# A change to a kernel

A Trainium2 kernel in raw Bass. Each change is traced through the code before it is run; then its result is given, and at the end why.

## The inputs

From the reference program:

~~~python
kernel_name = 'mk_sandwich_d1_jaxref_r4_343e3b'
_drawn_inputs = setup_inputs
def setup_inputs(seed: int=0):
    np.random.seed(seed)
    _w = jnp.asarray
    def _L0_attn_setup():
        import jax, jax.numpy as jnp
        import numpy as np
        H = 16
        G = 4
        THETA = 10000.0
        def _rope(x, cos, sin):
            x0 = x[..., ::2]
            x1 = x[..., 1::2]
            r0 = x0 * cos - x1 * sin
            r1 = x0 * sin + x1 * cos
            return jnp.stack([r0, r1], axis=-1).reshape(x.shape)
        key = jax.random.key(seed)
        ks = jax.random.split(key, 5)
        B, S, D = (2, 512, 256)
        return {'x': jax.random.normal(ks[0], (B, S, D), jnp.float32), 'Wq': jax.random.normal(ks[1], (D, D), jnp.float32) * 0.02, 'Wk': jax.random.normal(ks[2], (D, D // G), jnp.float32) * 0.02, 'Wv': jax.random.normal(ks[3], (D, D // G), jnp.float32) * 0.02, 'Wo': jax.random.normal(ks[4], (D, D), jnp.float32) * 0.02}
    _L0_attn_in = _L0_attn_setup()
    def _L0_ffn_setup():
        import jax, jax.numpy as jnp
        import numpy as np
        THRESH_FACTOR = 0.7
        def ternary_quantize(w):
            delta = THRESH_FACTOR * jnp.mean(jnp.abs(w))
            return jnp.where(w > delta, 1.0, jnp.where(w < -delta, -1.0, 0.0)).astype(w.dtype)
        key = jax.random.key(seed)
        k1, k2, k3 = jax.random.split(key, 3)
        B, S, D_IN, D_OUT = (8, 1024, 256, 256)
        inp = {'input': jax.random.normal(k1, (B, S, D_IN), dtype=jnp.float32), 'weight': jax.random.normal(k2, (D_OUT, D_IN), dtype=jnp.float32) * (1.0 / np.sqrt(D_IN)), 'alpha': jnp.ones((1,), dtype=jnp.float32), 'bias': jax.random.normal(k3, (D_OUT,), dtype=jnp.float32) * (1.0 / np.sqrt(D_IN))}
        return inp
    _L0_ffn_in = _L0_ffn_setup()
    _d = {'L0_attn_x': _L0_attn_in['x'], 'L0_attn_Wq': _L0_attn_in['Wq'], 'L0_attn_Wk': _L0_attn_in['Wk'], 'L0_attn_Wv': _L0_attn_in['Wv'], 'L0_attn_Wo': _L0_attn_in['Wo'], 'L0_ffn_weight': _L0_ffn_in['weight'], 'L0_ffn_alpha': _L0_ffn_in['alpha'], 'L0_ffn_bias': _L0_ffn_in['bias']}
    _x0 = _d['L0_attn_x']
    _d['L0_attn_x'] = jax.random.normal(jax.random.fold_in(jax.random.key(seed), 1), (8, 1024, 256), dtype=_x0.dtype)
    del _x0
    return _d
def setup_inputs(seed=0):
    import zlib
    import numpy as np
    out = dict(_drawn_inputs(seed))
    spreads = {}
    factors = {'L0_attn_Wq': 3.738, 'L0_attn_Wk': 3.697, 'L0_ffn_bias': 8.0}
    for name, (base, spread) in spreads.items():
        noise = np.random.default_rng([zlib.crc32(name.encode()), seed]).standard_normal(out[name].shape)
        drawn = base * np.exp(spread * noise) if base else spread * noise
        out[name] = jnp.asarray(drawn.astype(out[name].dtype))
    for name, factor in factors.items():
        out[name] = (out[name] * factor).astype(out[name].dtype)
    return out
~~~

## The kernel

This version passes the check below. Parts that the changes do not touch are left out, as marked.

~~~python
import concourse.bass as bass
from concourse import mybir
from contextlib import ExitStack
F32 = mybir.dt.float32
BF16 = mybir.dt.bfloat16
ALU = mybir.AluOpType
ACT = mybir.ActivationFunctionType
AX = mybir.AxisListType
P = 128
B, S, D = 8, 1024, 256
H, HKV = 16, 4
G = H // HKV
HD = D // H
NPAIR = HD // 2
HALF = S // 2
KT = S // P
ST = HALF // P
DT = D // P
EPS = 1e-5
THETA = 10000.0
SCALE = float(D) ** -0.5
THRESH = 0.7
QPARTS = (0, 0, 1, 1, 0, 2)
KPARTS = (0, 1, 0, 1, 2, 0)
NBLK = len(QPARTS)
KROWS = NBLK * HD
MROWS = 2
RING = 3
PSLOTS = 4
LAG = 2
STEPS = HKV * KT
LEAD = 12
TURN = (-LEAD) % KT + 1
LAST = B - 1
NGROUP = 2 * HKV
FOLD = 2 * G * HALF // P
VCOLS = 2 * HD
PRO = {11: [("XT", 0, 0), ("XT", 1, 0)], 12: [("XT", 0, 1), ("XT", 1, 1)],
       13: [("K",)], 17: [("Q", 0, 0)], 18: [("Q", 0, 1)], 20: [("V",)]}
PRO1 = {5: [("Q", 1, 0)], 6: [("Q", 1, 1)]}
PRO1_LEAD = {4 - LEAD: [("Q", 1, 0)], 5 - LEAD: [("Q", 1, 1)]}
EPI = {8: [("WO", 0)], 9: [("WO", 1)],
       19: [("HT", 0), ("HT", 1)], 23: [("FF", 0)], 24: [("FF", 1)]}
X_MOM, A_MOM = (0, 1, 2, 5, 6, 7, 8, 8), (9, 9, 10, 10)
Y_MOM, F_MOM = (13, 14, 15, 16), (26, 28, 29, 30)
INVERT, SCALED = {20: 0, 4: -1}, {25: 0, 7: -1}
X_NORM, A_NORM, Y_NORM, ACT_SPLIT, BIAS, F_NORM = 9, 11, 17, 20, 25, 31
K_ROT, Q_ROT, Q1_ROT = 15, 26, 7
K_SPLIT, Q_SPLIT, Q1_SPLIT = (17, 18, 20, 21), (5, 6, 6, 8, 8, 9), (18, 21, 23, 23, 24, 24)
Q_ROT0, Q_SPLIT0 = 23, (24, 25, 26, 27, 28, 29)
K_SWAP = 14
K_STAGE = 22
Q_LOAD = 10
ROT_OPS = (3, 6, 6)
ROT_ALL = sum(ROT_OPS)
SPLIT_OPS = (4, 6, 6)
SPLIT_ALL = sum(SPLIT_OPS)
SPLIT_ACT = 3 * DT
class Half:
    def __init__(self, b, qc, scores=True, maxima=STEPS, turned=range(1, HKV + 1), pro=None, pro1=None,
                 epi=None, base=0, first=0, steps=STEPS, load_x=None, flush=True):
        self.b, self.qc = b, qc
        self.scores = scores
        self.maxima = maxima
        self.turned = turned
        self.pro = pro
        self.pro1 = pro1
        self.epi = epi
        self.base = base
        self.first = first
        self.steps = range(first, steps)
        self.load_x = load_x
        self.flush = flush
        self.alone = not scores and not maxima
        self.very_first = scores and not flush
        self.group0 = b * NGROUP + qc * HKV
        self.pair0 = b * (NGROUP // 2) + qc * (HKV // 2)
        self.place = {}
        n = 0
        for s in self.steps:
            if scores:
                for j in range(G):
                    self.place["ST", s, j] = n
                    n += 1
            for job in self.jobs(s):
                self.place[job] = n
                n += 1
        self.count = n
    def turns(self, s):
        return s % KT == TURN and s // KT + 1 in self.turned
    def jobs(self, s):
        out = [("MT", s // KT)] if self.turns(s) else []
        if self.pro is not None:
            out += PRO.get(s, [])
        if self.pro1 is not None:
            out += (PRO1 if self.scores else PRO1_LEAD).get(s, [])
        if self.epi is not None:
            out += EPI.get(s, [])
        return out
    def done(self, *job):
        return self.base + self.place[job] + 1
def sandwich_kernel(nc, x, wq, wk, wv, wo, wf, alpha, bias, rope_q, rope_k, out):
    ctx = ExitStack()
    with ctx:
        def sb(name, shape, dt):
            return ctx.enter_context(nc.sbuf_tensor(name, shape, dt))
        def sem(name):
            return ctx.enter_context(nc.semaphore(name))
# ... lines 109 to 131 left out
        inv_dram = nc.dram_tensor("inv_sums_dram", (DT, 2 * G, HALF), F32, kind="Internal").ap()
        attnT = sb("attnT", [P, DT, HALF], F32)
        actT = sb("actT", [P, DT, HALF], F32)
        act_parts = sb("act_parts", [P, 3, DT, HALF], BF16)
        act = sb("act", [P, ST, D], F32)
        res = sb("res", [P, ST, D], F32)
# ... lines 138 to 155 left out
        def stats(name, n):
            return (sb(f"{name}_bn", [P, n, 6], F32), sb(f"{name}_mv", [P, n, 2], F32),
                    sb(f"{name}_nm", [P, n], F32), sb(f"{name}_ve", [P, n], F32),
                    sb(f"{name}_rs", [P, n], F32))
        st_x, st_a, st_y, st_f = stats("sx", KT), stats("sa", ST), stats("sy", ST), stats("sf", ST)
        ring = ctx.enter_context(nc.psum_tensor("ring", [P, RING, 512], F32))
        smax = ctx.enter_context(nc.psum_tensor("smax", [P, 2, 2, 512], F32))
        pv = ctx.enter_context(nc.psum_tensor("pv", [P, 512], F32))
        passed = sem("passed")
        proj_loaded = sem("proj_loaded")
        late_loaded = sem("late_loaded")
        consts = sem("consts")
        w_cols = sem("w_cols")
        w_prep = sem("w_prep")
        abs_done = sem("abs_done")
        x_loaded = sem("x_loaded")
        res_loaded = sem("res_loaded")
        ring_full = sem("ring_full")
        ring_read = sem("ring_read")
        max_full = sem("max_full")
        max_read = sem("max_read")
        max_split = sem("max_split")
        max_loaded = sem("max_loaded")
        pv_step = sem("pv_step")
        heads_read = sem("heads_read")
        heads_moved = sem("heads_moved")
        inverted = sem("inverted")
        inv_stored = sem("inv_stored")
        inv_spread = sem("inv_spread")
        v_ready = sem("v_ready")
        x_mom = sem("x_mom")
        a_mom = sem("a_mom")
        y_mom = sem("y_mom")
        f_mom = sem("f_mom")
        x_norm = sem("x_norm")
        a_norm = sem("a_norm")
        y_norm = sem("y_norm")
        f_norm = sem("f_norm")
        act_split = sem("act_split")
        biased = sem("biased")
        rot_step = sem("rot_step")
        parts_step = sem("parts_step")
        q_loaded = [sem("q_loaded0"), sem("q_loaded1")]
        k_swapped = sem("k_swapped")
        k_staged = sem("k_staged")
        k_loaded = [sem(f"k_loaded{g}") for g in range(HKV)]
        divided = sem("divided")
        stored = sem("stored")
        def schedule(half, eng, prepare=None):
            h = Half(0, 0, scores=False, maxima=0, turned=(), pro=0, flush=False)
            half(h)
            at = h.count
            if prepare:
                prepare(at)
            h = Half(0, 0, scores=False, turned=(0,), base=at, first=-LEAD, steps=0,
                     load_x=1, pro1=0, flush=False)
            half(h)
            at += h.count
            h = Half(0, 0, pro=1, base=at, flush=False)
            half(h)
            at += h.count
            n1 = Half(0, 1, pro1=0, epi=(0, 0)).count
            n0 = Half(0, 0, pro=0, epi=(0, 0)).count
            with eng.Fori(0, B - 2) as b:
                base = b * (n1 + n0) + at
                half(Half(b, 1, pro1=b + 1, epi=(b, 0), base=base, load_x=b + 2))
                half(Half(b + 1, 0, pro=b + 2, epi=(b, 1), base=base + n1))
            at += (B - 2) * (n1 + n0)
            h = Half(B - 2, 1, pro1=LAST, epi=(B - 2, 0), base=at)
            half(h)
            at += h.count
            h = Half(LAST, 0, epi=(B - 2, 1), base=at)
            half(h)
            at += h.count
            h = Half(LAST, 1, epi=(LAST, 0), maxima=STEPS - LEAD, turned=range(1, HKV), base=at)
            half(h)
            at += h.count
            h = Half(B, 0, scores=False, maxima=0, turned=(), epi=(B - 1, 1), base=at)
            half(h)
        def at_least(eng, s, value):
            if not isinstance(value, int) or value > 0:
                eng.wait_ge(s, value)
        def root(eng, st, n, mom, norm, nth):
            _, _, _, ve, rs = st
            eng.wait_ge(mom, (nth + 1) * (2 * n + 2))
            eng.tensor_tensor(rs[:, :], ve[:, :], m_half[:, 0:n], ALU.pow).then_inc(norm, 1)
        def normalise(eng, dst, src, st, n, norm, nth, per):
            _, _, nm, _, rs = st
            eng.wait_ge(norm, RAISED + nth * per + 1)
            eng.sem_inc(passed, 1)
            for t in range(n):
                eng.tensor_scalar(dst[:, t, :], src[:, t, :], nm[:, t:t + 1], rs[:, t:t + 1],
                                  ALU.add, ALU.mult).then_inc(norm, 1)
        def rotate_k(eng, h):
            own, other = rot_in[:, 0, 0, :], rot_in[:, 0, 1, :]
            eng.wait_ge(k_swapped, (h.pro + 1) * 4 * 16)
            at_least(eng, rot_step, h.pro * ROT_ALL)
            eng.tensor_tensor(rot_mul[:, 0, :], own, cs_k[:, 0, :], ALU.mult).then_inc(rot_step, 1)
            eng.tensor_tensor(rot_mul[:, 1, :], other, cs_k[:, 1, :], ALU.mult).then_inc(rot_step, 1)
            eng.wait_ge(rot_step, h.pro * ROT_ALL + 2)
            at_least(eng, parts_step, h.pro * SPLIT_ALL)
            eng.tensor_tensor(rot_out[:, 0, :], rot_mul[:, 0, :], rot_mul[:, 1, :],
                              ALU.add).then_inc(rot_step, 1)
        def rotate_q(eng, h, row, a):
            cs = cs_q[:, :, a * HALF:(a + 1) * HALF]
            even, odd = rot_in[:, 1, 0, :], rot_in[:, 1, 1, :]
            before = row * ROT_ALL + sum(ROT_OPS[:a + 1])
            eng.wait_ge(ring_read, h.done("Q", a, 1))
            eng.wait_ge(rot_step, before)
            eng.tensor_tensor(rot_mul[:, 0, :], even, cs[:, 0, :], ALU.mult).then_inc(rot_step, 1)
            eng.tensor_tensor(rot_mul[:, 1, :], odd, cs[:, 1, :], ALU.mult).then_inc(rot_step, 1)
            eng.tensor_tensor(rot_mul[:, 2, :], even, cs[:, 1, :], ALU.mult).then_inc(rot_step, 1)
            eng.tensor_tensor(rot_mul[:, 3, :], odd, cs[:, 0, :], ALU.mult).then_inc(rot_step, 1)
            eng.wait_ge(rot_step, before + 4)
            eng.wait_ge(parts_step, row * SPLIT_ALL + sum(SPLIT_OPS[:a + 1]))
            eng.tensor_tensor(rot_out[:, 0, :], rot_mul[:, 0, :], rot_mul[:, 1, :],
                              ALU.subtract).then_inc(rot_step, 1)
            eng.tensor_tensor(rot_out[:, 1, :], rot_mul[:, 2, :], rot_mul[:, 3, :],
                              ALU.add).then_inc(rot_step, 1)
        def norm_attention(eng, nth):
            normalise(eng, act, act, st_a, ST, a_norm, nth, ST + 2)
            eng.wait_ge(a_norm, RAISED + nth * (ST + 2) + ST + 1)
            eng.wait_ge(res_loaded, (nth + 1) * 16)
            eng.tensor_tensor(res[:, :, :], res[:, :, :], act[:, :, :], ALU.add).then_inc(a_norm, 1)
        def split_act(eng, h, nth):
            at = nth * SPLIT_ACT
            for dt in range(DT):
                src, dst = actT[:, dt, :], [act_parts[:, m, dt, :] for m in range(3)]
                eng.wait_ge(ring_read, h.done("HT", dt))
                eng.tensor_tensor(src, src, dst[0], ALU.subtract).then_inc(act_split, 1)
                eng.wait_ge(act_split, at + dt * 3 + 1)
                eng.sem_inc(passed, 1)
                eng.tensor_copy(dst[1], src).then_inc(act_split, 1)
                eng.wait_ge(act_split, at + dt * 3 + 2)
                eng.tensor_tensor(dst[2], src, dst[1], ALU.subtract).then_inc(act_split, 1)
        def add_bias(eng, h):
            eng.wait_ge(ring_read, h.done("FF", 1))
            for t in range(ST):
                eng.tensor_tensor(act[:, t, :], act[:, t, :], bias_sb[:, :], ALU.add).then_inc(biased, 1)
        def norm_forward(eng, nth):
            normalise(eng, act, act, st_f, ST, f_norm, nth, ST + 2)
            eng.wait_ge(f_norm, RAISED + nth * (ST + 2) + ST + 1)
            eng.tensor_tensor(res[:, :, :], res[:, :, :], act[:, :, :], ALU.add).then_inc(f_norm, 1)
        def scale_heads(eng, h, pair):
            eng.wait_ge(inv_spread, (h.pair0 + pair + 1) * 16)
            if pair < 0:
                eng.wait_ge(ring_full, h.base)
            elif h.epi is not None:
                eng.wait_ge(ring_full, h.done("WO", 1))
            eng.sem_inc(passed, 1)
            eng.tensor_tensor(attnT[:, pair % DT, :], pairs[:, pair % DT, :], inv_rows[:, pair % DT, :], ALU.mult)\
               .then_inc(divided, 1)
        def roots(eng, h, s):
            if h.pro is not None and s == X_NORM:
                root(eng, st_x, KT, x_mom, x_norm, h.pro)
            if h.epi is not None:
                nth = h.epi[0] * 2 + h.epi[1]
                for at, st, mom, norm in ((A_NORM, st_a, a_mom, a_norm), (Y_NORM, st_y, y_mom, y_norm),
                                          (F_NORM, st_f, f_mom, f_norm)):
                    if s == at:
                        root(eng, st, ST, mom, norm, nth)
        def between(eng, h, s):
            if s in SCALED and (h.scores if SCALED[s] >= 0 else h.flush):
                scale_heads(eng, h, SCALED[s])
            if h.pro is not None:
                if s == X_NORM:
                    normalise(eng, x_in, x_in, st_x, KT, x_norm, h.pro, KT + 1)
                if s == K_ROT:
                    rotate_k(eng, h)
                if s == (Q_ROT0 if h.alone else Q_ROT):
                    rotate_q(eng, h, h.pro, 0)
            if h.pro1 is not None and s == (Q1_ROT if h.scores else 6 - LEAD):
                rotate_q(eng, h, h.pro1, 1)
            if h.epi is not None:
                nth = h.epi[0] * 2 + h.epi[1]
                if s == A_NORM:
                    norm_attention(eng, nth)
                if s == Y_NORM:
                    normalise(eng, act, res, st_y, ST, y_norm, nth, ST + 1)
                if s == ACT_SPLIT:
                    split_act(eng, h, nth)
                if s == BIAS:
                    add_bias(eng, h)
                if s == F_NORM:
                    norm_forward(eng, nth)
        block = ctx.enter_context(nc.Block())
        @block.sync
        def _(eng):
            eng.sem_inc(stored, RAISED)
            eng.dma_start(x_in[:, :, :], x[0, :, :].rearrange("(t p) d -> p t d", p=P)).then_inc(x_loaded, 16)
            for dst, src in ((wk_in, wk), (wq_in, wq), (wv_sb, wv)):
# ... lines 347 to 351 left out
            eng.dma_start(bias_sb[:, :], bias.partition_broadcast(P)).then_inc(late_loaded, 16)
            eng.dma_start(alpha_sb[:, :], alpha.partition_broadcast(P)).then_inc(late_loaded, 16)
            def load_q(b, qc):
                before = b * SPLIT_ALL + sum(SPLIT_OPS[:1 + qc])
                for part, ready in ((0, 1), (1, 4), (2, 6)):
                    eng.wait_ge(parts_step, before + ready)
                    for blk, eo in [(m, eo) for m in range(NBLK) if QPARTS[m] == part for eo in range(2)]:
                        r = blk * HD + eo * NPAIR
                        eng.dma_start(q_rows[r:r + NPAIR, qc, :, :],
                                      q_parts[:, part, eo, qc, :]).then_inc(q_loaded[qc], 16)
            def stage_k(b):
                for g in range(HKV):
                    at_least(eng, k_loaded[g], b * 16)
                eng.sem_inc(passed, 1)
                place_k(b, k_next)
            def swap_k(h):
                eng.wait_ge(ring_read, h.done("K"))
                eng.sem_inc(passed, 1)
                for tile in range(4):
                    own, other = tile * NPAIR * HKV, (tile ^ 1) * NPAIR * HKV
                    eng.dma_start(rot_in[own:own + NPAIR * HKV, 0, 1, :],
                                  rot_in[other:other + NPAIR * HKV, 0, 0, :]).then_inc(k_swapped, 16)
            def place_k(b, dst):
                for part, ready in ((0, 1), (1, 3), (2, 4)):
                    eng.wait_ge(parts_step, b * SPLIT_ALL + ready)
                    for blk, a in [(m, a) for m in range(NBLK) if KPARTS[m] == part for a in range(2)]:
                        eng.dma_start(dst[blk * HD:(blk + 1) * HD, :, a * HALF:(a + 1) * HALF],
                                      k_parts[a * P // 2:(a + 1) * P // 2, part, :]).then_inc(k_staged, 16)
            def take_k(b, g):
                eng.wait_ge(k_staged, (b + 1) * 16 * 2 * NBLK)
                eng.dma_start(k_rows[0:KROWS, g, :], k_next[:, g, :]).then_inc(k_loaded[g], 16)
            def load_res(b, qc):
                eng.wait_ge(stored, RAISED + (b * 2 + qc) * 16)
                eng.dma_start(res[:, :, :], x[bass.ds(b, 1), qc * HALF:(qc + 1) * HALF, :]
                              .rearrange("a (t p) d -> p (a t) d", p=P)).then_inc(res_loaded, 16)
            def move_heads(h, g):
                eng.wait_ge(heads_read, h.group0 + g + 1)
                eng.sem_inc(passed, 1)
                if g % 2 == 0:
                    at_least(eng, divided, h.pair0 + g // 2 - 1)
                    eng.sem_inc(passed, 1)
                r = g % 2 * (P // 2)
                eng.dma_start(pairs[r:r + P // 2, g // 2 % 2, :], heads[0:P:2, g % 2, :])\
                   .then_inc(heads_moved, 16)
                eng.dma_start(sums[r:r + P // 2, g // 2 % 2, :], heads[1:P:VCOLS, g % 2, :])\
                   .then_inc(heads_moved, 16)
            def spread_inverses(h, pair):
                eng.wait_ge(inverted, h.pair0 + pair + 1)
                eng.sem_inc(passed, 1)
                at_least(eng, divided, h.pair0 + pair)
                eng.sem_inc(passed, 1)
                eng.dma_start(inv_dram[pair % DT, :, :].rearrange("j (k n) -> (j k) n", n=FOLD),
                              inv_sums[:, pair % DT, :]).then_inc(inv_stored, 16)
                eng.wait_ge(inv_stored, (h.pair0 + pair + 1) * 16)
                eng.sem_inc(passed, 1)
                eng.dma_start(inv_rows[:, pair % DT, :],
                              inv_dram[pair % DT, :, :].unsqueeze(1).broadcast_to([2 * G, HD, HALF]))\
                   .then_inc(inv_spread, 16)
            def half(h):
                if h.load_x is not None:
                    eng.wait_ge(ring_full, h.base)
                    eng.sem_inc(passed, 1)
                    eng.dma_start(x_in[:, :, :], x[bass.ds(h.load_x, 1), :, :]
                                  .rearrange("a (t p) d -> p (a t) d", p=P)).then_inc(x_loaded, 16)
                if h.epi is not None:
                    load_res(*h.epi)
                if h.scores or h.flush:
                    eng.wait_ge(ring_full, h.base)
                    eng.sem_inc(passed, 1)
                if h.scores and h.qc == 0 and h.flush:
                    take_k(h.b, HKV - 1)
                for s in h.steps:
                    if s % KT == LAG and ((s > LAG and h.scores) or (s == LAG and h.flush)):
                        move_heads(h, s // KT - 1)
                    if s in INVERT and (h.scores if INVERT[s] >= 0 else h.flush):
                        spread_inverses(h, INVERT[s])
                    if s == Q_LOAD and h.scores and h.pro1 is not None:
                        load_q(h.pro1, 0)
                    if s == Q_LOAD and h.scores and h.qc == 0:
                        load_q(h.b, 1)
                    if h.turns(s):
                        nxt = h.qc * HKV + s // KT + 1
                        qc, g = nxt // HKV % 2, nxt % HKV
                        eng.wait_ge(ring_read, h.done("MT", s // KT))
                        eng.dma_start(q_rows[KROWS:KROWS + MROWS, qc, g * G:(g + 1) * G, :],
                                      max_rows[:, nxt % 2, :]).then_inc(max_loaded, 16)
                    if h.scores and h.qc == 1 and s % KT == 0 and s > 0 and h.b is not LAST:
                        eng.wait_ge(ring_full, h.done("ST", s - 1, G - 1))
                        take_k(h.b + 1, s // KT - 1)
                    if h.pro is not None and s == K_SWAP:
# ... lines 442 to 453 left out
                if h.alone and h.pro is not None:
                    load_q(0, 0)
                    eng.wait_ge(k_staged, 16 * 2 * NBLK)
                    for g in range(HKV):
                        eng.sem_inc(k_loaded[g], 16)
            schedule(half, eng)
            eng.wait_ge(stored, RAISED + 2 * B * 16)
        @block.gpsimd
        def _(eng):
            for s in (x_norm, a_norm, y_norm, f_norm):
                eng.sem_inc(s, RAISED)
            eng.memset(ident[:, :], 0.0).then_inc(consts, 1)
            eng.memset(ident_h[:, :], 0.0).then_inc(consts, 1)
# ... lines 467 to 477 left out
            def take_v(h, b, g):
                eng.sem_inc(passed, 1)
                eng.tensor_copy(v_cols[:, g, :, :].rearrange("p k (c v) -> p k c v", v=2)[:, :, :, 0], v_next[:, :, g * HD:(g + 1) * HD])\
                   .then_inc(v_ready, 1)
            def half(h):
                for s in h.steps:
                    if h.scores and h.flush and h.qc == 0 and s == 3:
                        eng.wait_ge(pv_step, h.group0 * KT)
                        take_v(h, h.b, HKV - 1)
                    if h.scores and h.qc == 1 and s % KT == 3 and s > KT and h.b is not LAST:
                        g = s // KT - 1
                        eng.wait_ge(pv_step, (h.group0 + g + 1) * KT)
                        take_v(h, h.b + 1, g)
                    if h.alone and h.pro is not None and s == K_ROT:
                        eng.wait_ge(ring_read, h.done("V"))
                        for g in range(HKV):
                            take_v(h, 0, g)
# ... lines 495 to 497 left out
            def prepare(at):
                eng.wait_ge(proj_loaded, 5 * 16)
                eng.wait_ge(late_loaded, 4 * 16)
            schedule(half, eng, prepare)
        @block.scalar
        def _(eng):
            def prepare(at):
                eng.wait_ge(late_loaded, 4 * 16)
                eng.activation(wf_neg[:, :, :], wf_in[:, :, :], ACT.Abs, accum_out=abs_sum[:, :])\
                   .then_inc(abs_done, 1)
                eng.wait_ge(w_prep, WP_TURNED)
                eng.activation(wfT[:, 0, :], ring[:, 0, 0:D], ACT.Copy).then_inc(abs_done, 1)
                eng.activation(wfT[:, 1, :], ring[:, 0, D:2 * D], ACT.Copy).then_inc(abs_done, 1)
            def move(dst, src):
                eng.activation(dst, src, ACT.Copy).then_inc(ring_read, 1)
            def half(h):
                n = 0
                for s in h.steps:
                    if s % KT == LAG and ((s > LAG and h.scores) or (s == LAG and h.flush)):
                        read_heads(h, s // KT - 1)
                    if h.scores:
                        step = h.group0 * KT + s
                        at_least(eng, pv_step, step - PSLOTS + 1)
                        for j in range(G):
                            eng.wait_ge(ring_full, h.done("ST", s, j))
                            eng.activation(probs[:, s % PSLOTS, j, :], ring[:, n % RING, :], ACT.Exp,
                                           scale=SCALE).then_inc(ring_read, 1)
                            n += 1
                    for job in h.jobs(s):
                        kind, a = job[0], job[1:]
                        src = ring[:, n % RING, :]
                        eng.wait_ge(ring_full, h.done(*job))
                        if kind == "MT":
                            par = (a[0] + 1) % 2
                            at_least(eng, max_loaded, (h.group0 + a[0]) * 16)
                            move(max_rows[:, par, :], src[0:MROWS * G * ST, 0:P // 2].bitcast(BF16))
                        elif kind == "XT":
                            move(xT[:, a[0], a[1] * HALF:(a[1] + 1) * HALF], src)
                        elif kind == "K":
                            at_least(eng, rot_step, (h.pro - 1) * ROT_ALL + 2)
                            move(rot_in[:, 0, 0, :], src)
                        elif kind == "Q":
                            row = h.pro1 if a[0] else h.pro
                            at_least(eng, rot_step, row * ROT_ALL + (7 if a[0] else -2))
                            move(rot_in[:, 1, a[1], :], src)
                        elif kind == "V":
                            at_least(eng, v_ready, h.pro * HKV)
                            move(v_next[:, :, :].rearrange("p t n -> p (t n)"), src)
                        elif kind == "HT":
                            eng.activation(actT[:, a[0], :], src, ACT.Copy)
                            move(act_parts[:, 0, a[0], :], src)
                        elif kind == "WO":
                            eng.wait_ge(f_norm, RAISED + (h.epi[0] * 2 + h.epi[1]) * (ST + 2))
                            move(act[:, 2 * a[0]:2 * a[0] + 2, :].rearrange("p t n -> p (t n)"), src)
                        elif kind == "FF":
                            eng.activation(act[:, 2 * a[0]:2 * a[0] + 2, :].rearrange("p t n -> p (t n)"),
                                           src, ACT.Copy, scale=alpha_sb[:, 0:1]).then_inc(ring_read, 1)
                        n += 1
            def read_heads(h, g):
                nth = h.group0 + g
                eng.wait_ge(pv_step, (nth + 1) * KT)
                at_least(eng, heads_moved, (nth - 1) * 32)
                eng.activation(heads[:, g % 2, :], pv[:, :], ACT.Copy).then_inc(heads_read, 1)
            schedule(half, eng, prepare)
        @block.tensor
        def _(eng):
            eng.wait_ge(consts, CONSTS)
            def prepare(at):
                eng.wait_ge(ring_read, at)
                eng.wait_ge(abs_done, 1)
                eng.matmul(ring[:, 1, 0:1], ones[:, :], abs_sum[:, :], start=True, stop=True)\
                   .then_inc(w_prep, 1)
                eng.wait_ge(w_prep, WP_TURNED - 1)
                for dt in range(DT):
                    for ot in range(DT):
                        mm = eng.transpose(ring[:, 0, dt * D + ot * P:dt * D + (ot + 1) * P],
                                           wf_tern[:, ot, dt * P:(dt + 1) * P], ident[:, :])
                mm.then_inc(w_prep, 1)
                eng.wait_ge(abs_done, 3)
            def maxima(h, g, unit):
                nth = h.group0 + g
                at = h.qc * HKV + g
                qc, kv, row = at // HKV % 2, at % HKV, h.b + at // NGROUP
                if unit == 0:
                    eng.wait_ge(q_loaded[qc], (row + 1) * 16 * 2 * NBLK)
                    eng.wait_ge(k_loaded[kv], (row + 1) * 16)
                at_least(eng, max_read, nth * G * ST + unit - 1)
                j, qt = unit // ST, unit % ST
                for c in range(2):
# ... lines 587 to 590 left out
            def values(h, s):
                step = h.group0 * KT + s
                g, kt = s // KT % HKV, s % KT
                if kt == 0:
                    at_least(eng, heads_read, h.group0 + s // KT)
                    if h.qc == 0:
                        eng.wait_ge(v_ready, h.b * HKV + g + 1)
                if s >= 0:
                    eng.wait_ge(ring_read, h.done("ST", s, G - 1))
                else:
                    eng.wait_ge(ring_read, h.base)
                for j in range(G):
                    mm = eng.matmul(pv[j * VCOLS:(j + 1) * VCOLS, :], v_cols[:, g, kt, :],
# ... lines 604 to 606 left out
            def half(h):
                n = 0
                for s in h.steps:
                    g, kt = s // KT, s % KT
                    mg, mkt = (s + LEAD) // KT, (s + LEAD) % KT
                    for j in range(G):
                        if j == 0 and h.scores and kt == 0:
                            eng.wait_ge(max_loaded, (h.group0 + g + 1) * 16)
                        if h.scores:
                            at_least(eng, ring_read, h.base + (n - RING + 1 if n >= RING else 0))
                            eng.matmul(ring[:, n % RING, :],
                                       k_rows[:, g, kt * P:(kt + 1) * P],
# ... lines 619 to 625 left out
                    for job in h.jobs(s):
                        kind, a = job[0], job[1:]
                        dst = ring[:, n % RING, :]
                        at_least(eng, ring_read, h.base + (n - RING + 1 if n >= RING else 0))
                        if kind == "MT":
                            nth = h.group0 + a[0] + 1
                            par = (a[0] + 1) % 2
                            eng.wait_ge(max_split, (nth + 1) * 2)
# ... lines 634 to 642 left out
                        elif kind == "K":
                            if h.alone:
                                eng.wait_ge(proj_loaded, 5 * 16)
                                eng.wait_ge(w_cols, 4 * DT)
                            eng.wait_ge(ring_read, h.done("XT", 1, 1))
                            for dt in range(DT):
                                for half_of, eo in ((0, 0), (0, 1), (1, 0), (1, 1)):
# ... lines 650 to 660 left out
                        elif kind == "V":
                            for t in range(KT):
                                for dt in range(DT):
                                    mm = eng.matmul(dst[:, t * HKV * HD:(t + 1) * HKV * HD],
                                                    xT[:, dt, t * P:(t + 1) * P], wv_sb[:, dt, :],
                                                    start=(dt == 0), stop=(dt == DT - 1))
                        elif kind == "HT":
                            eng.wait_ge(y_norm, RAISED + (h.epi[0] * 2 + h.epi[1] + 1) * (ST + 1))
                            for t in range(ST):
                                mm = eng.transpose(dst[:, t * P:(t + 1) * P],
                                                   act[:, t, a[0] * P:(a[0] + 1) * P], ident[:, :])
                        elif kind == "WO":
                            eng.wait_ge(divided, (h.epi[0] * 2 + h.epi[1] + 1) * 2)
                            for t in range(2):
                                for dt in range(DT):
                                    mm = eng.matmul(dst[:, t * D:(t + 1) * D],
                                                    attnT[:, dt, (2 * a[0] + t) * P:(2 * a[0] + t + 1) * P],
                                                    wo_sb[:, dt, :], start=(dt == 0), stop=(dt == DT - 1))
                        elif kind == "FF":
                            eng.wait_ge(act_split, (h.epi[0] * 2 + h.epi[1] + 1) * SPLIT_ACT)
                            for t in range(2):
                                for k in range(3 * DT):
                                    m, dt = k // DT, k % DT
                                    mm = eng.matmul(dst[:, t * D:(t + 1) * D],
                                                    act_parts[:, m, dt, (2 * a[0] + t) * P:(2 * a[0] + t + 1) * P],
                                                    wfT[:, dt, :], start=(k == 0), stop=(k == 3 * DT - 1))
                        mm.then_inc(ring_full, 1)
# ... lines 688 to 690 left out
        def _(eng):
            def part_columns():
                eng.wait_ge(proj_loaded, 5 * 16)
                for dt in range(DT):
                    for eo in range(2):
                        eng.tensor_copy(wq_sb[:, dt, eo, :, :],
                                        wq_in[:, dt, :].rearrange("p (h i e) -> p e i h", h=H, e=2)[:, eo])\
                           .then_inc(w_cols, 1)
                        eng.tensor_copy(wk_sb[:, dt, eo, :, :],
                                        wk_in[:, dt, :].rearrange("p (h i e) -> p e i h", h=HKV, e=2)[:, eo])\
                           .then_inc(w_cols, 1)
# ... lines 702 to 717 left out
            def moments(src, st, n, mom, nth, t, tiles):
# ... lines 719 to 722 left out
                if t + tiles == n:
                    eng.wait_ge(mom, at + n)
                    eng.sem_inc(passed, 1)
                    for i in range(n):
                        eng.bn_aggr(mv[:, i, :], bn[:, i, :]).then_inc(mom, 1)
# ... lines 728 to 730 left out
            def split_k(row, i):
                src, dst = rot_out[:, 0, :], [k_parts[:, m, :] for m in range(3)]
                before = row * SPLIT_ALL
                if i == 0:
                    eng.wait_ge(rot_step, row * ROT_ALL + ROT_OPS[0])
                    at_least(eng, k_staged, row * 16 * 2 * NBLK)
                    eng.tensor_copy(dst[0], src).then_inc(parts_step, 1)
                else:
# ... lines 739 to 744 left out
            def split_q(row, a, i):
                src, dst = rot_out[:, :, :], [q_parts[:, m, :, a, :] for m in range(3)]
                before = row * SPLIT_ALL + sum(SPLIT_OPS[:a + 1])
                if i == 0:
                    eng.wait_ge(rot_step, row * ROT_ALL + sum(ROT_OPS[:a + 2]))
                    at_least(eng, q_loaded[a], row * 16 * 2 * NBLK)
                    eng.tensor_copy(dst[0], src).then_inc(parts_step, 1)
                elif i == 3:
                    eng.wait_ge(parts_step, before + 3)
                    eng.tensor_copy(dst[1], src).then_inc(parts_step, 1)
                else:
                    eo = (i - 1) % 3
                    eng.wait_ge(parts_step, before + i - eo)
                    out_ = src if i < 3 else dst[2]
                    eng.tensor_tensor(out_[:, eo, :], src[:, eo, :], dst[i // 3][:, eo, :], ALU.subtract)\
                       .then_inc(parts_step, 1)
            def pieces(s, when):
                return [i for i, at in enumerate(when) if at == s]
            def due(s, when):
                return (when.index(s), when.count(s)) if s in when else None
            def reduce_max(h, g, unit):
                eng.wait_ge(max_full, (h.group0 + g) * G * ST + unit + 1)
                eng.tensor_reduce(row_max[:, g % 2, unit:unit + 1],
                                  smax[:, unit % 2, :, :].rearrange("p c n -> p (c n)"),
                                  AX.X, ALU.max).then_inc(max_read, 1)
            def invert(h, pair):
                eng.wait_ge(heads_moved, (h.pair0 + pair + 1) * 2 * 32)
                eng.reciprocal(inv_sums[:, pair % DT, :], sums[:, pair % DT, :]).then_inc(inverted, 1)
            def split_max(h, g):
                nth, par = h.group0 + g, g % 2
                eng.wait_ge(max_read, (nth + 1) * G * ST)
                if h.scores:
                    eng.wait_ge(ring_full, h.done("MT", g - 3) if g >= 3 else h.base)
                m1, m2 = max_parts[:, par, 0, :], max_parts[:, par, 1, :]
                eng.tensor_copy(m1, row_max[:, par, :]).then_inc(max_split, 1)
                eng.wait_ge(max_split, nth * 2 + 1)
                eng.tensor_tensor(m2, row_max[:, par, :], m1, ALU.subtract).then_inc(max_split, 1)
            def half(h):
                if h.epi is not None:
                    nth_epi = h.epi[0] * 2 + h.epi[1]
                for s in h.steps:
                    g, part = (s + LEAD) // KT, (s + LEAD) % KT
                    if s < h.maxima:
                        if part == 0:
                            at_least(eng, max_split, (h.group0 + g - 1) * 2)
                        reduce_max(h, g, 2 * part)
                        reduce_max(h, g, 2 * part + 1)
                        if part == KT - 1:
                            split_max(h, g)
                    if s in INVERT and (h.scores if INVERT[s] >= 0 else h.flush):
                        invert(h, INVERT[s])
                    if h.pro is not None:
                        if now := due(s, X_MOM):
                            if now[0] == 0:
                                eng.wait_ge(x_loaded, (h.pro + 1) * 16)
                                eng.wait_ge(x_norm, RAISED + h.pro * (KT + 1))
                            moments(x_in, st_x, KT, x_mom, h.pro, *now)
                        if h.alone:
                            between(eng, h, s)
                            if s == X_NORM:
                                part_columns()
                        if s in K_SPLIT:
                            split_k(h.pro, K_SPLIT.index(s))
                        if h.alone and s in Q_SPLIT0:
                            split_q(h.pro, 0, Q_SPLIT0.index(s))
                    if h.pro1 is not None:
                        if h.scores and s in Q_SPLIT:
                            for i in pieces(s, Q_SPLIT):
                                split_q(h.pro1, 0, i)
                        if h.scores and s in Q1_SPLIT:
                            for i in pieces(s, Q1_SPLIT):
                                split_q(h.pro1, 1, i)
                    if h.very_first and s in Q_SPLIT:
                        for i in pieces(s, Q_SPLIT):
                            split_q(0, 1, i)
                    if h.epi is not None:
                        if h.alone:
                            between(eng, h, s)
                        if now := due(s, A_MOM):
                            if now[0] == 0:
                                eng.wait_ge(a_norm, RAISED + nth_epi * (ST + 2))
                            eng.wait_ge(ring_read, h.done("WO", now[0] // 2))
                            moments(act, st_a, ST, a_mom, nth_epi, *now)
                        if now := due(s, Y_MOM):
                            if now[0] == 0:
                                eng.wait_ge(a_norm, RAISED + (nth_epi + 1) * (ST + 2))
                                eng.wait_ge(y_norm, RAISED + nth_epi * (ST + 1))
                            moments(res, st_y, ST, y_mom, nth_epi, *now)
                        if now := due(s, F_MOM):
                            if now[0] == 0:
                                eng.wait_ge(biased, (nth_epi + 1) * ST)
                                eng.wait_ge(f_norm, RAISED + nth_epi * (ST + 2))
                            moments(act, st_f, ST, f_mom, nth_epi, *now)
            schedule(half, eng, prepare)
RAISED = 1
CONSTS = 8
WP_TURNED = 7
def rope_tables():
    import numpy as np
    inv = 1.0 / THETA ** (np.arange(0, D, 2, dtype=np.float32) / np.float32(D))
    ang = np.arange(S, dtype=np.float32)[None, :] * inv.astype(np.float32)[:, None]
    cs = np.stack([np.cos(ang), np.sin(ang)]).astype(np.float32)
    q = cs.reshape(2, H, NPAIR, S).transpose(0, 2, 1, 3).reshape(2, P, S)
    c, sn = (cs[i, :NPAIR].reshape(NPAIR, 2, HALF).transpose(1, 0, 2) for i in range(2))
    k = np.zeros((2, 2, NPAIR, HKV, 2, HALF), np.float32)
    k[:, :, :, :, 0] = c[:, None, :, None]
    k[:, 0, :, :, 1] = -sn[:, :, None]
    k[:, 1, :, :, 1] = sn[:, :, None]
    return np.ascontiguousarray(q), k.reshape(P, 2, HALF)
_INS = ["L0_attn_x", "L0_attn_Wq", "L0_attn_Wk", "L0_attn_Wv", "L0_attn_Wo", "L0_ffn_weight",
        "L0_ffn_alpha", "L0_ffn_bias"]
def kernel(**inputs):
    import numpy as np
    import concourse.bacc as bacc
    from concourse.bass_utils import run_bass_kernel_spmd as run
    nc = bacc.Bacc("TRN2", target_bir_lowering=False, num_devices=1)
    arrays = {f"in_{n}": np.ascontiguousarray(inputs[n]) for n in _INS}
    arrays["rope_q"], arrays["rope_k"] = rope_tables()
    args = [nc.dram_tensor(n, a.shape, F32, kind="ExternalInput").ap() for n, a in arrays.items()]
    out = nc.dram_tensor("out_0", (B, S, D), F32, kind="ExternalOutput").ap()
    sandwich_kernel(nc, *args, out)
    r = run(nc, [arrays], core_ids=[0])
    return r.results[0]["out_0"]
~~~

## The check

Each version is built for the chip and then run in the instruction-level simulator with its race detector on. The run must end, and the outputs must be finite and agree with the reference within bounds. A version can fail by a data race, a semaphore race, a deadlock, NaN or inf, wrong values, a read of memory that it has not written, or a refusal by the build. The simulator fills memory that was never written with NaN and refuses most reads of bytes that still belong to an earlier tile.

## Change 1, to the kernel above

~~~diff
--- before.py
+++ after.py
@@ -40,13 +40,13 @@
 PRO1 = {5: [("Q", 1, 0)], 6: [("Q", 1, 1)]}
 PRO1_LEAD = {4 - LEAD: [("Q", 1, 0)], 5 - LEAD: [("Q", 1, 1)]}
 EPI = {8: [("WO", 0)], 9: [("WO", 1)],
-       19: [("HT", 0), ("HT", 1)], 23: [("FF", 0)], 24: [("FF", 1)]}
+       19: [("HT", 0), ("HT", 1)], 24: [("FF", 0)], 25: [("FF", 1)]}
 X_MOM, A_MOM = (0, 1, 2, 5, 6, 7, 8, 8), (9, 9, 10, 10)
-Y_MOM, F_MOM = (13, 14, 15, 16), (26, 28, 29, 30)
-INVERT, SCALED = {20: 0, 4: -1}, {25: 0, 7: -1}
-X_NORM, A_NORM, Y_NORM, ACT_SPLIT, BIAS, F_NORM = 9, 11, 17, 20, 25, 31
-K_ROT, Q_ROT, Q1_ROT = 15, 26, 7
-K_SPLIT, Q_SPLIT, Q1_SPLIT = (17, 18, 20, 21), (5, 6, 6, 8, 8, 9), (18, 21, 23, 23, 24, 24)
+Y_MOM, F_MOM = (13, 14, 15, 16), (28, 28, 29, 30)
+INVERT, SCALED = {22: 0, 4: -1}, {27: 0, 7: -1}
+X_NORM, A_NORM, Y_NORM, ACT_SPLIT, BIAS, F_NORM = 9, 11, 17, 20, 26, 31
+K_ROT, Q_ROT, Q1_ROT = 15, 27, 7
+K_SPLIT, Q_SPLIT, Q1_SPLIT = (17, 18, 21, 22), (5, 6, 6, 8, 8, 9), (18, 21, 24, 24, 25, 25)
 Q_ROT0, Q_SPLIT0 = 23, (24, 25, 26, 27, 28, 29)
 K_SWAP = 14
 K_STAGE = 22
@@ -191,6 +191,7 @@
         a_norm = sem("a_norm")
         y_norm = sem("y_norm")
         f_norm = sem("f_norm")
+        act_part = sem("act_part")
         act_split = sem("act_split")
         biased = sem("biased")
         rot_step = sem("rot_step")
@@ -281,7 +282,7 @@
             at = nth * SPLIT_ACT
             for dt in range(DT):
                 src, dst = actT[:, dt, :], [act_parts[:, m, dt, :] for m in range(3)]
-                eng.wait_ge(ring_read, h.done("HT", dt))
+                eng.wait_ge(act_part, nth + 1)
                 eng.tensor_tensor(src, src, dst[0], ALU.subtract).then_inc(act_split, 1)
                 eng.wait_ge(act_split, at + dt * 3 + 1)
                 eng.sem_inc(passed, 1)
@@ -386,6 +387,8 @@
                               .rearrange("a (t p) d -> p (a t) d", p=P)).then_inc(res_loaded, 16)
             def move_heads(h, g):
                 eng.wait_ge(heads_read, h.group0 + g + 1)
+                eng.sem_inc(passed, 1)
+                at_least(eng, heads_moved, (h.group0 + g) * 32)
                 eng.sem_inc(passed, 1)
                 if g % 2 == 0:
                     at_least(eng, divided, h.pair0 + g // 2 - 1)
@@ -544,8 +547,7 @@
                             at_least(eng, v_ready, h.pro * HKV)
                             move(v_next[:, :, :].rearrange("p t n -> p (t n)"), src)
                         elif kind == "HT":
-                            eng.activation(actT[:, a[0], :], src, ACT.Copy)
-                            move(act_parts[:, 0, a[0], :], src)
+                            move(actT[:, a[0], :], src)
                         elif kind == "WO":
                             eng.wait_ge(f_norm, RAISED + (h.epi[0] * 2 + h.epi[1]) * (ST + 2))
                             move(act[:, 2 * a[0]:2 * a[0] + 2, :].rearrange("p t n -> p (t n)"), src)
@@ -818,6 +820,9 @@
                         for i in pieces(s, Q_SPLIT):
                             split_q(0, 1, i)
                     if h.epi is not None:
+                        if s == ACT_SPLIT:
+                            eng.wait_ge(ring_read, h.done("HT", 1))
+                            eng.tensor_copy(act_parts[:, 0, :, :], actT[:, :, :]).then_inc(act_part, 1)
                         if h.alone:
                             between(eng, h, s)
                         if now := due(s, A_MOM):
~~~

### Trace

1. The hunks, in order.
 - `EPI`: FF jobs move from steps 23, 24 to 24, 25. `F_MOM` becomes (28, 28, 29, 30), `INVERT` and `SCALED` keys become 22 and 27, `BIAS` 26, `Q_ROT` 27, `K_SPLIT` (17, 18, 21, 22), `Q1_SPLIT` (18, 21, 24, 24, 25, 25).
 - A semaphore `act_part` is added.
 - `split_act` waits `act_part >= nth + 1` in place of `ring_read`.
 - `move_heads` gains a wait on `heads_moved` and a `passed` increment.
 - ScalarE "HT" writes only `actT`; the write of `act_parts[:, 0]` goes away.
 - VectorE at step 20 waits on `ring_read` for ("HT", 1) and copies `actT` to `act_parts[:, 0]`, incrementing `act_part`.

2. Legality of the new copy. Source `actT[:, :, :]` is [128, 2, 512] F32 and destination `act_parts[:, 0, :, :]` is [128, 2, 512] BF16, both SBUF, on VectorE. The shapes match, and a casting copy is already used in `split_q`. No buffer grows. One semaphore is added to about fifty-five, against the 256 on the core, of which some are reserved.

3. Who writes `act_parts[:, 0]` before it is read? Readers are `split_act` (subtract of `dst[0]`) and the FF matmuls. The copy covers both `dt` at once. `split_act` waits `act_part >= nth + 1`. FF waits `act_split >= (nth + 1) * 6`, and the first of those six follows `act_part`. So the chain is ScalarE `ring_read`, VectorE `act_part`, then `act_split`, then TensorE. Closed for both readers.

4. Values of `act_part`. The epi halves are (b,0), (b,1) for b = 0..5 in the loop, then (6,0), (6,1), (7,0), (7,1): 16 in all. First trip waits 1; trip nth = 7 waits 8; the last, nth = 15, waits 16, and exactly 16 increments exist. Only VectorE increments it, one per half, so no other increment can meet the wait.

5. Can the copy overwrite bytes that the previous FF still reads? The copy waits `ring_read` for HT 1; ScalarE read that after `ring_full`; TensorE issued HT after the previous half's FF. The PSUM page of the Trainium skill states that MATMULs start and complete in program order. The old FF reads have ended.

6. Can ScalarE overwrite `actT` while the previous copy or subtraction reads it? The new HT evacuation waits for the HT `ring_full`. TensorE passed the previous FF only at `act_split` full, which follows all in-place subtractions and, through `act_part`, the VectorE copy. Closed. Within one half, the in-place subtraction for dt = 0 and dt = 1 follows the complete copy because the copy is one instruction and its increment is attached.

7. The lone last half runs `between` on VectorE itself. The copy stands before `between(eng, h, s)`, so at step 20 `act_part` is incremented to 16 and then awaited by the same queue. The reversed order would have hung; the printed order does not. The wait also covers the same-engine read after write.

8. Does the new VectorE wait close a cycle? At step 20 VectorE waits for HT at step 19. HT needs `y_norm`, from moments at 13 to 16 on VectorE and normalising at 17. TensorE's visible wait in `maxima` at step 19 asks for `max_read` of `unit - 1`, that is reads of step 18 and earlier. The MT of step 21 comes later and uses `max_split` from step 19. ScalarE at step 19 needs `pv_step` of step 15. None depends on VectorE at or after its copy. The body of `maxima` and the GPSIMD loop's `between` call are partly left out; the printed waits give no cycle.

9. FF at 24 waits for `act_split` made at 20, and GPSIMD there waits only for the VectorE copy. `add_bias` at 26 waits for FF 1 of step 25. VectorE at 28 waits `biased`. `due(28, F_MOM)` gives (0, 2), 29 gives (2, 1), 30 gives (3, 1): four tiles. `A_MOM` already passes pairs. The root and `norm_forward` at 31 follow. FF's write of `act` comes after HT's transposes, in TensorE order. Closed.

10. Job places. `Half.__init__` derives `place` and `count` from `EPI`, and every engine uses the same class. The count per half is unchanged, and `n % RING` on TensorE and ScalarE walks the same job list.

11. Invert and scale. Sync issues `move_heads(h, 1)` at 18, VectorE inverts pair 0 at 22 after `heads_moved` of 64 more, sync spreads at 22, and the scaling at 27 waits `inv_spread`. Does slot 0 of `pairs` or `sums` get rewritten first? Its next write is g = 0 of the next half at step 10, behind `divided >= pair0 - 1`, which counts that scaling. At sync step 4 the spread of pair -1 waits `divided >= pair0 - 1`, met by GPSIMD step 27 of the previous half. WO at 8 waits both divisions. `attnT[:, 0]` is written after WO 1 of step 9. Closed.

12. Could sync at 22 hang, with the spread before staging K? The spread waits `inverted` from VectorE step 22; staging then waits `parts_step` up to 4, with the last piece at VectorE step 22 after the invert. VectorE at 22 waits for `heads_moved` from sync step 18 and `max_full`. No edge goes back to sync's later work. The staging call is left out, but `stage_k` and `place_k` show its waits.

13. Rotation. `rotate_q(row, 0)` at 27 waits `parts_step >= row * 16 + 4`, met at 22; in the first half `Q_ROT0` is 23, still after 22. The ScalarE Q 1 at step 5 of the next half waits `rot_step` of `row * 15 + 7`, met by GPSIMD 27. The split of Q1 ends at 25, before the next K rotation at 15 of the next half, which waits `parts_step` anyway; `load_q(h.b, 1)` at step 10 of that half waits its pieces too. Closed.

14. The `move_heads` wait. With index N = `group0 + g`, N * 32 is the sum of all earlier moves, two DMAs of 16 each. For N = 0 `at_least` skips it; for N = 1 it is 32; for the final flush N = 63 gives 2016. It awaits only DMAs issued earlier on sync, so it cannot hang. It makes waits at multiples of 32 unambiguous, which the Trainium skill's DMA page supports: two DMAs in flight on one semaphore can fill each other's count.

15. Numbers: part 0 is still the bf16 cast of the same F32 values, now cast by VectorE; the residual subtractions compensate for whichever rounding is used, and `actT` still reaches the three parts in full.

16. Forecast: no fault was found. The riskiest new access is the VectorE write of `act_parts[:, 0]`, closed by `eng.wait_ge(ring_read, h.done("HT", 1))` before it and `eng.wait_ge(act_part, nth + 1)` after it. The remaining doubt lies in lines left out around GPSIMD's step loop and `maxima`.

Verdict before the run: it passes the check (chance of passing: 90 in 100).

### Result

The version passed the check.

## Why change 1 passed

A near version failed with a semaphore race:

~~~text
SemaphoreRace: Activation (I-4045) waits for semaphore $117 heads_moved >= 1952, which can be met by SP (I-655) (incremented it to 1936), SP (I-656) (incremented it to 1952) and also by SP (I-661) (incremented it to 1968), SP (I-662) (incremented it to 1984): on hardware the wait may pass after either.
~~~

From that version to this one:

~~~diff
--- before.py
+++ after.py
@@ -41,11 +41,11 @@
 PRO1_LEAD = {4 - LEAD: [("Q", 1, 0)], 5 - LEAD: [("Q", 1, 1)]}
 EPI = {8: [("WO", 0)], 9: [("WO", 1)],
-       19: [("HT", 0), ("HT", 1)], 23: [("FF", 0)], 24: [("FF", 1)]}
+       19: [("HT", 0), ("HT", 1)], 24: [("FF", 0)], 25: [("FF", 1)]}
 X_MOM, A_MOM = (0, 1, 2, 5, 6, 7, 8, 8), (9, 9, 10, 10)
-Y_MOM, F_MOM = (13, 14, 15, 16), (26, 28, 29, 30)
-INVERT, SCALED = {22: 0, 4: -1}, {26: 0, 7: -1}
-X_NORM, A_NORM, Y_NORM, ACT_SPLIT, BIAS, F_NORM = 9, 11, 17, 20, 25, 31
-K_ROT, Q_ROT, Q1_ROT = 15, 26, 7
-K_SPLIT, Q_SPLIT, Q1_SPLIT = (17, 18, 21, 22), (5, 6, 6, 8, 8, 9), (18, 21, 23, 23, 24, 24)
+Y_MOM, F_MOM = (13, 14, 15, 16), (28, 28, 29, 30)
+INVERT, SCALED = {22: 0, 4: -1}, {27: 0, 7: -1}
+X_NORM, A_NORM, Y_NORM, ACT_SPLIT, BIAS, F_NORM = 9, 11, 17, 20, 26, 31
+K_ROT, Q_ROT, Q1_ROT = 15, 27, 7
+K_SPLIT, Q_SPLIT, Q1_SPLIT = (17, 18, 21, 22), (5, 6, 6, 8, 8, 9), (18, 21, 24, 24, 25, 25)
 Q_ROT0, Q_SPLIT0 = 23, (24, 25, 26, 27, 28, 29)
 K_SWAP = 14
@@ -388,4 +388,6 @@
             def move_heads(h, g):
                 eng.wait_ge(heads_read, h.group0 + g + 1)
+                eng.sem_inc(passed, 1)
+                at_least(eng, heads_moved, (h.group0 + g) * 32)
                 eng.sem_inc(passed, 1)
                 if g % 2 == 0:
~~~

The place most easily broken is `heads_moved`, which `move_heads` raises by 16 from each of two DMAs, with moves N and N+1 on one semaphore. ScalarE's `read_heads` waits `at_least(eng, heads_moved, (nth - 1) * 32)` before it overwrites `heads[:, g % 2, :]`.

In the near version's message, 1952 = 61 * 32, so nth = 62. The half (LAST, 1) has `group0` 60, so this is g = 2. SP (I-655) and (I-656) reach 1936 and 1952 and are move 60. SP (I-661) and (I-662) reach 1968 and 1984 and are move 61. Nothing printed there holds move 61 until move 60 has landed: read 61 asks only for 1920. Increments of move 61 can therefore fill the count while move 60 still reads heads slot 0.

This version adds `at_least(eng, heads_moved, (h.group0 + g) * 32)`. For move 61 it is 1952, so all of move 60 has landed before move 61 is issued, and only I-655 and I-656 style increments can meet the wait.

The rule is in the message. The Trainium skill's DMA page gives it too: DMAs in flight sharing a semaphore can fill each other's count. The first kernel shows no such ordering line either. Why it passed is not shown.

On a chip. No chip run of this version is shown, and a pass in the simulator leaves that open.

The trace in hindsight. The forecast was right. Step 14 decided it: it recounted 32, 2016 and the two DMAs of 16, and gave the reason that counts on one semaphore can be filled by a later move. It did not name the ScalarE wait in `read_heads`, the one at risk, and step 16 ranked the `act_parts` copy above it.

Step 2 is false in "about fifty-five": the printed list holds 44 semaphores, 45 with `act_part`. The limit is untouched.

Step 8 rested partly on left-out lines of `maxima` and the GPSIMD loop, and step 12 on the left-out staging call. The pass settles their doubt about a deadlock in the simulator.

To carry over. When a move of steps changes timing around DMAs that share one semaphore, check for each exact wait whether the next DMA can be issued before the earlier ones have landed, and which line on the issuing queue prevents it.
